# A change to a kernel

A Trainium2 kernel in raw Bass. Each change is traced through the code before it is run; then its result is given, and at the end why.

## The inputs

From the reference program:

~~~python
kernel_name = 'mk_decoder_preln_d2_seqx_r8_105e98'
~~~

The reference program's inputs, by name, type and shape:

~~~text
x: float32 [16, 128, 256]
ctx_1024: float32 [16, 128, 128]
mask_BxS2_bf1: bool [16, 128]
L0_attn_Wqkv: float32 [768, 256]
L0_attn_Wout: float32 [256, 256]
L0_xattn_Wq: float32 [256, 2048]
L0_xattn_Wk: float32 [128, 2048]
L0_xattn_Wv: float32 [128, 2048]
L0_xattn_Wo: float32 [2048, 256]
L0_xattn_gq: float32 [128]
L0_xattn_gk: float32 [128]
L0_ffn_router_weight: float32 [8, 256]
L0_ffn_sh_gate: float32 [1024, 256]
L0_ffn_sh_up: float32 [1024, 256]
L0_ffn_sh_down: float32 [256, 1024]
L0_ffn_r_gate: float32 [128, 256]
L0_ffn_r_up: float32 [128, 256]
L0_ffn_r_down: float32 [256, 128]
L1_attn_Wq: float32 [256, 256]
L1_attn_bq: float32 [256]
L1_attn_Wk: float32 [256, 64]
L1_attn_bk: float32 [64]
L1_attn_Wv: float32 [256, 64]
L1_attn_bv: float32 [64]
L1_attn_Wo: float32 [256, 256]
L1_attn_bo: float32 [256]
L1_xattn_Wq: float32 [256, 2048]
L1_xattn_Wk: float32 [128, 1024]
L1_xattn_Wv: float32 [128, 1024]
L1_xattn_Wo: float32 [2048, 256]
L1_ffn_gate_w: float32 [1024, 256]
L1_ffn_up_w: float32 [1024, 256]
L1_ffn_down_w: float32 [256, 1024]
~~~

## The kernel

This version passes the check below. Parts that the changes do not touch are left out, as marked.

~~~python
import numpy as np
import concourse.bass as bass
from concourse import mybir
from contextlib import ExitStack
F32 = mybir.dt.float32
BF16 = mybir.dt.bfloat16
F32R = mybir.dt.float32r
I32 = mybir.dt.int32
HIGH_BITS = -(1 << 12)
ALU = mybir.AluOpType
ACT = mybir.ActivationFunctionType
AX = mybir.AxisListType
P = 128
BATCHES = 16
PARTS = ((0, 0), (0, 1), (1, 0))
EMBED = 256
# ... lines 17 to 19 left out
def nonneg(count):
    return max(count, 0) if isinstance(count, int) else count
class Chain:
    def __init__(self, engine, sem, per):
        self.engine, self.sem, self.per = engine, sem, per
# ... lines 25 to 42 left out
class Core:
    def __init__(self, nc, ctx):
# ... lines 45 to 61 left out
        self.region = [ctx.enter_context(nc.sbuf_tensor("weights_even", [P, 10240], F32)), None]
        self.banks = [ctx.enter_context(nc.psum_tensor(f"bank{n}", [P, 512], F32)) for n in range(8)]
# ... lines 64 to 71 left out
class Layer:
    def __init__(self, core, n, name, ctx):
        self.parity, self.used = n % 2, 0
        self.core, self.nc, self.name, self.ctx = core, core.nc, name, ctx
# ... lines 76 to 86 left out
    def sbuf(self, name, shape, dtype=F32):
        return self.ctx.enter_context(self.nc.sbuf_tensor(f"{self.name}_{name}", shape, dtype))
    def sem(self, name):
        self.used += 1
        return self.core.semaphores[self.parity][self.used - 1]
    def clear_last_layers_semaphores(self, sp):
        last = [s.num for s in self.core.semaphores[1 - self.parity]]
# ... lines 94 to 99 left out
    def dve_normalise(self, dve, b):
        dve.wait_ge(self.hT_filled, nonneg(b))
        dve.tensor_scalar(self.h[:, :], self.core.batch_x(b), self.core.column(self.core.mean, b),
                          self.core.column(self.core.rstd, b), ALU.subtract, ALU.mult)\
# ... lines 104 to 127 left out
class Statistics:
    def __init__(self, layer, name, batches):
        self.core, self.batches = layer.core, batches
# ... lines 131 to 134 left out
    def dve(self, dve, first, k=1):
        core, columns = self.core, slice(first, first + self.batches)
        for j in range(self.batches):
            last = dve.bn_stats(self.stats[:, j, :], core.batch_x(first + j))
# ... lines 139 to 147 left out
    def pool_rstd(self, pool, first, k=1):
        core, columns = self.core, slice(first, first + self.batches)
# ... lines 150 to 191 left out
def load_weights(sp, core, n, dram, places=None, parts=2):
    columns = dram.shape[1]
    for k in range(parts):
        a, e = columns * k // parts, columns * (k + 1) // parts
        place = places[k] if places else core.region[n % 2][:, a:e]
        sp.dma_start(place[:, 0:e - a], dram[:, a:e], max_dma_last_dim=8192)\
# ... lines 198 to 201 left out
def left_to_next(b):
    return isinstance(b, int) and b >= LEFT_BY_ONE
def batch_there(b):
    return not isinstance(b, int) or 0 <= b < BATCHES
def causal_attention(nc, core, dram, weights, next_weights, high_weights, low_weights):
# ... lines 207 to 214 left out
    with ExitStack() as ctx:
        layer = Layer(core, n, "causal", ctx)
        sem, sbuf = layer.sem, layer.sbuf
        region = core.region[n]
        at = 0
        def place(columns, pattern=None, **sizes):
# ... lines 221 to 225 left out
        wqk = place(EC * 2 * EMBED, "p (c n) -> p c n", c=EC)
        wv, wo = (place(EC * EMBED, "p (c n) -> p c n", c=EC) for k in range(2))
# ... lines 228 to 233 left out
        qk_cos, qk_sin, qk = (place(2 * EMBED) for k in range(3))
        hT = [layer.hT, place(EC * P, "p (c t) -> p c t", c=EC)]
        qT_bf = [sbuf(f"qT_bf{s}", [P, EC, P], BF16) for s in range(2)]
        kT_bf = [sbuf(f"kT_bf{s}", [P, EC, 2, P], BF16) for s in range(2)]
        q_own = [place(EC * 2 * P, "p (c h t) -> p c h t", c=EC, h=2) for s in range(2)]
        kT = [place(EC * P, "p (c t) -> p c t", c=EC) for s in range(2)]
        values = [sbuf(f"values{s}", [P, HEADS, TILE]) for s in range(2)]
        maxima = [sbuf(f"maxima{s}", [P, SLOTS, PER], BF16) for s in range(2)]
        probs = place(SLOTS * PER * P, "p (g x) -> p g x", g=SLOTS)
        outT = place(PER * P, "p (m q) -> p m q", m=PER)
# ... lines 244 to 248 left out
        high_slice = [place(SLICE) for s in range(2)]
# ... lines 250 to 265 left out
        def chunk_at_end_of(t):
            return t + 3 if isinstance(t, int) and t + 3 in range(1, CHUNKS) else None
        def begins(b):
            return isinstance(b, int) and b < 2
# ... lines 270 to 285 left out
        def _(pool):
# ... lines 287 to 294 left out
            def mask_maxima(b, s, pair):
                for j in range(2):
# ... lines 297 to 300 left out
                    with nc.allow_low_precision("the maximum only shifts a softmax's exponents"):
                        pool.tensor_tensor(masked_maxima[g][:, :, :],
                                           maxima[s][:, g, :].unsqueeze(2).to_broadcast([P, PER, P]),
                                           later.unsqueeze(1).to_broadcast([P, PER, P]), ALU.subtract)\
                            .then_inc(maxima_masked, 1)
            def split_weights(b, s):
                part = slice_of(to_split, b)
                pool.wait_ge(weights_high, b + 1)
                pool.tensor_tensor(slice_of(low_weights, b), part, high_slice[s][:, :], ALU.subtract)\
                    .then_inc(weights_low, 1)
                pool.wait_ge(weights_low, b + 1)
                pool.tensor_tensor(slice_of(high_weights, b), part, slice_of(low_weights, b).bitcast(F32),
                                   ALU.subtract).then_inc(weights_split, 1)
# ... lines 314 to 402 left out
        def _(dve):
# ... lines 404 to 446 left out
            def take_high(b, s):
                if isinstance(b, int) and b == 0:
# ... lines 449 to 452 left out
            def step(t, s):
# ... lines 454 to 473 left out
                if isinstance(t, int) and t == 1:
# ... lines 475 to 477 left out
        def _(pe):
# ... lines 479 to 481 left out
            def scores(b, s, pair):
                if pair == 0:
                    if isinstance(b, int) and b == 0:
# ... lines 485 to 625 left out
def pool_round(pool, scratch, out, step, done):
    step(pool.tensor_tensor(scratch.scaled[:, :], scratch.scaled[:, :], scratch.rounder[:, :], ALU.add))
    step(pool.tensor_tensor(scratch.scaled[:, :], scratch.scaled[:, :], scratch.rounder[:, :], ALU.subtract))
# ... lines 629 to 636 left out
def there(i):
    return not isinstance(i, int) or 0 <= i < TOTAL_GROUPS
# ... lines 639 to 650 left out
def normed_cross_attention(nc, core, dram, next_weights, high_weights, low_weights):
# ... lines 652 to 656 left out
    with ExitStack() as ctx:
        layer = Layer(core, n, "cross1", ctx)
        sem, sbuf = layer.sem, layer.sbuf
# ... lines 660 to 666 left out
        probsT = [sbuf(f"{half}_probsT", [P, PER, P], F32R) for half in ("high", "low")]
        heads = [[sbuf(f"{half}_heads{x}", [P, PER, P], F32R) for half in ("high", "low")] for x in range(2)]
        wo_split = [sbuf(f"{half}_wo", [P, HEADS, EMBED], F32R) for half in ("high", "low")]
        context = [sbuf(f"context{s}", [P, P]) for s in range(2)]
        context_halves = [[sbuf(f"{half}_context{s}", [P, P], F32R) for half in ("high", "low")] for s in range(2)]
        high = [sbuf(f"high{s}", [P, EC + 1, P], F32R) for s in range(2)]
        low = [sbuf(f"low{s}", [P, EC + 1, P], F32R) for s in range(2)]
# ... lines 674 to 681 left out
        bank_q, bank_k, bank_qT, bank_kT, bank_scores, bank_probsT, bank_out, bank_y = core.banks
# ... lines 683 to 702 left out
        def fused_weights(k, half):
            return wo_split[half][:, 2 * k:2 * k + 2, :].rearrange("p h n -> p (h n)")
        def loads(b, s):
            return 16 * ((b - s) // 2 + 1) if isinstance(b, int) else (b - s) * 8 + 16
# ... lines 707 to 721 left out
        def _(pool):
# ... lines 723 to 745 left out
            def low_context(b, s):
                pool.wait_ge(context_high, b + 1)
                pool.tensor_tensor(context_halves[s][1][:, :], context[s][:, :],
                                   context_halves[s][0][:, :].bitcast(F32), ALU.subtract).then_inc(context_low, 1)
            def step(t, s):
                for g in range(GROUPS):
# ... lines 752 to 762 left out
                    if isinstance(i, int) and i == -1:
# ... lines 764 to 766 left out
        def _(act):
# ... lines 768 to 770 left out
            def copy_high(b, s):
# ... lines 772 to 774 left out
                act.activation(high[s][:, :, :], bank_kT[:, 0:EMBED + P].rearrange("p (c t) -> p c t", t=P),
# ... lines 776 to 840 left out
        def _(dve):
            def fused_lows(k):
                dve.wait_ge(fused_high, k + 1)
                dve.tensor_tensor(fused_weights(k, 1), fused_banks[k][:, :], fused_weights(k, 0).bitcast(F32),
                                  ALU.subtract).then_inc(fused_low, 1)
# ... lines 846 to 867 left out
            def make_low_heads(i, x):
                dve.wait_ge(heads_high, i + 1)
                dve.tensor_tensor(heads[x][1][:, :, :], four(bank_out), heads[x][0][:, :, :].bitcast(F32),
                                  ALU.subtract).then_inc(heads_low, 1)
            def make_low_probsT(i):
                dve.wait_ge(probsT_high, i + 1)
                dve.tensor_tensor(probsT[1][:, :, :], four(bank_probsT), probsT[0][:, :, :].bitcast(F32), ALU.subtract)\
# ... lines 875 to 883 left out
            def make_low(b, s):
                dve.wait_ge(high_ready, b + 1)
                dve.tensor_tensor(low[s][:, :, :], bank_kT[:, 0:EMBED + P].rearrange("p (c t) -> p c t", t=P),
                                  high[s][:, :, :].bitcast(F32), ALU.subtract).then_inc(halves_ready, 1)
# ... lines 888 to 892 left out
            def update_x(b):
                dve.wait_ge(added, GROUPS * (b + 1))
                dve.tensor_tensor(core.batch_x(b), core.batch_x(b), bank_y[:, 0:EMBED], ALU.add)\
# ... lines 896 to 900 left out
            def step(t, s):
                for g in range(GROUPS):
# ... lines 903 to 929 left out
                    if isinstance(i, int) and i == -1:
# ... lines 931 to 933 left out
        def _(pe):
# ... lines 935 to 954 left out
            def add_halves(out, s, chunks, first_column, g):
                jobs = [(c, a, b) for c in chunks for a, b in PARTS]
                for k, (c, a, b) in enumerate(jobs):
                    at = first_column + c % EC * HEADS * D + g * PER * D
                    half = (high, low)[a][s]
                    last = pe.matmul(out, half[:, c, :], split_weights[b][:, at:at + PER * D],
# ... lines 961 to 1000 left out
            def weigh_context(i, b, s, g):
# ... lines 1002 to 1005 left out
                for m, (a, c) in enumerate(PARTS):
                    last = pe.matmul(bank_out[:, :], context_halves[s][a][:, :],
                                     probsT[c][:, :, :].rearrange("p h q -> p (h q)"),
                                     start=(m == 0), stop=(m == len(PARTS) - 1))
                last.then_inc(out_filled, 1)
            def add_output(i, x, b, s, g):
# ... lines 1012 to 1014 left out
                jobs = [(g * PER + j, j, a, c) for j in range(PER) for a, c in PARTS]
                for m, (h, j, a, c) in enumerate(jobs):
                    last = pe.matmul(bank_y[:, 0:EMBED], heads[x][a][:, j, :], wo_split[c][:, h, :],
# ... lines 1018 to 1047 left out
def pair_there(p):
    return not isinstance(p, int) or 0 <= p < PAIRS
# ... lines 1050 to 1052 left out
INTER = 1024
GATE_UP_JOBS, TURNED_EARLY = 2 * EC * INTER // 512, 4
def gate_up_job(k):
    return k % (2 * EC) // EC, k % EC, k // (2 * EC)
def job_source(weights, k, i):
    w, c, half = gate_up_job(k)
    at = w * EC * INTER + (4 * half + i) * EMBED + c * P
    return weights[:, at:at + P]
def job_target(split, k):
    w, c, half = gate_up_job(k)
    at = w * EC * INTER + c * INTER + half * 512
    return split[:, at:at + 512]
def masked_cross_attention(nc, core, dram, next_weights, quantised_h, split):
# ... lines 1066 to 1076 left out
    with ExitStack() as ctx:
        layer = Layer(core, n, "cross4", ctx)
        sem, sbuf = layer.sem, layer.sbuf
# ... lines 1080 to 1091 left out
        wo_split = [sbuf(f"{half}_wo", [P, HEADS, EMBED], F32R) for half in ("high", "low")]
        areas = [region[:, k * JOBS * P:(k + 1) * JOBS * P] for k in range(6)]
        qT, probs, probsT = ([four(a) for a in areas[2 * k:2 * k + 2]] for k in range(3))
        heads = [[sbuf(f"{half}_heads{x}", [P, JOBS, P], F32R) for half in ("high", "low")] for x in range(2)]
        hT = [[sbuf(f"{half}_hT{s}", [P, EC, BOTH, P], F32R) for half in ("high", "low")] for s in range(2)]
# ... lines 1097 to 1123 left out
        bank_probsT, bank_out, bank_y = core.banks[4], core.banks[5], core.banks[6:8]
# ... lines 1125 to 1145 left out
        def fused_weights(k, half):
            if k < FUSED_QK:
                c, g = k // HEADS_PER_BANK, k % HEADS_PER_BANK
                return wqk_split[half][:, c, g * 512:(g + 1) * 512]
            h = (k - FUSED_QK) * 2
            return wo_split[half][:, h:h + 2, :].rearrange("p h n -> p (h n)")
        def pair_ahead(p):
            return pair_there(p) and (not isinstance(p, int) or BOTH * p < QUANTISED_AHEAD)
        def loads(p, s):
            return 16 * ((p - s) // 2 + 1) if isinstance(p, int) else (p - s) * 8 + 16
# ... lines 1156 to 1175 left out
        def _(pool):
# ... lines 1177 to 1186 left out
            def round_h(q, part):
# ... lines 1188 to 1192 left out
                elif part == 1:
                    pool.wait_ge(h_round_chain, base + 1)
                    pool.tensor_tensor(scaled[:, :], scaled[:, :], rounder[:, :], ALU.subtract)\
# ... lines 1196 to 1313 left out
        def _(dve):
# ... lines 1315 to 1317 left out
            dve.tensor_scalar(key_bias[:, :], core.mask[:, :], 1.0, -NEG, ALU.subtract, ALU.mult)\
# ... lines 1319 to 1359 left out
            def make_low_hT(b, s, k):
                dve.wait_ge(high_ready, b + 1)
                dve.tensor_tensor(hT[s][1][:, :, k, :], bank_h[:, 0:EMBED].rearrange("p (c t) -> p c t", c=EC),
                                  hT[s][0][:, :, k, :].bitcast(F32), ALU.subtract).then_inc(low_ready, 1)
            for k in range(FUSED):
                dve.wait_ge(fused_high, k + 1)
                dve.tensor_tensor(fused_weights(k, 1), core.banks[FUSED_BANKS[k]][:, :],
                                  fused_weights(k, 0).bitcast(F32), ALU.subtract).then_inc(fused_low, 1)
                if k in TURNED_AFTER:
                    make_low_hT(TURNED_AFTER.index(k), 0, TURNED_AFTER.index(k))
            def make_low_heads(i, x):
                dve.wait_ge(heads_high, i + 1)
                dve.tensor_tensor(heads[x][1][:, :, :], four(bank_out), heads[x][0][:, :, :].bitcast(F32),
                                  ALU.subtract).then_inc(heads_low, 1)
# ... lines 1374 to 1385 left out
            def scale_slice(b, k):
                if isinstance(b, int) and b == 0:
# ... lines 1388 to 1391 left out
            def update_x(b, p, s, k):
                dve.wait_ge(added, GROUPS * (p + 1))
                dve.tensor_tensor(core.batch_x(b), core.batch_x(b), bank_y[s][:, k * EMBED:(k + 1) * EMBED],
# ... lines 1395 to 1399 left out
            def make_low_late_weights():
                for k in range(TURNED_EARLY):
                    dve.wait_ge(turned_high, k + 1)
                    dve.tensor_tensor(job_target(split[1], k), core.banks[k][:, :], job_target(split[0], k).bitcast(F32),
                                      ALU.subtract).then_inc(turned_low, 1)
# ... lines 1405 to 1447 left out
        def _(pe):
# ... lines 1449 to 1479 left out
            def project_q(i, p, s, g):
# ... lines 1481 to 1485 left out
                jobs = [(c, a, b) for c in range(EC) for a, b in PARTS]
# ... lines 1487 to 1524 left out
            def add_output(i, x, p, s, g):
# ... lines 1526 to 1528 left out
                jobs = [(k, j, a, b) for k in range(BOTH) for j in range(PER) for a, b in PARTS]
                for m, (k, j, a, b) in enumerate(jobs):
                    last = pe.matmul(bank_y[s][:, k * EMBED:(k + 1) * EMBED], heads[x][a][:, k * PER + j, :],
# ... lines 1532 to 1567 left out
def gated_mlp(nc, core, dram, next_weights):
    n = 2
    INTER, EXPERTS = 1024, 8
    TILES = INTER // P + 1
    QUAD = 4
    QUADS = BATCHES // QUAD
    LAST = TILES - 1
    PER_TILE = 2 * EC * P + EMBED
    ROUTER_AT = TILES * PER_TILE
    COLUMNS = ROUTER_AT + EC * EXPERTS
    STRIP = 32
    with ExitStack() as ctx:
        layer = Layer(core, n, "mlp", ctx)
        sem, sbuf = layer.sem, layer.sbuf
        region = core.region[n % 2]
        split_weights = [sbuf(f"{name}_weights", [P, ROUTER_AT], F32R) for name in ("high", "low")]
# ... lines 1584 to 1587 left out
        hT = [sbuf(f"{name}_hT", [P, EC, QUAD * P], F32R) for name in ("high", "low")]
# ... lines 1589 to 1591 left out
        halves = [[sbuf(f"{name}_inner{s}", [P, QUAD * P], F32R) for name in ("high", "low")] for s in range(2)]
# ... lines 1593 to 1595 left out
        gap, ratio, both, share, weight_half = (sbuf(f"router{k}", [P, QUAD]) for k in range(5))
        bank_h, bank_y = core.banks[0:2], core.banks[6:8]
# ... lines 1598 to 1615 left out
        def downs(i):
            q, k = divmod(i, TILES)
# ... lines 1618 to 1625 left out
        def _(pool):
            def low_inner(i):
                pool.wait_ge(inner_high, i + 1)
                pool.wait_ge(tile_down, downs(i - 2))
                pool.tensor_tensor(halves[i % 2][1][:, :], inner[i % 2][:, :],
                                   halves[i % 2][0][:, :].bitcast(F32), ALU.subtract).then_inc(inner_low, 1)
# ... lines 1632 to 1637 left out
            for q in range(QUADS):
                for k in range(TILES):
                    low_inner(TILES * q + k)
# ... lines 1641 to 1645 left out
        def _(act):
# ... lines 1647 to 1652 left out
            def high_h(q):
                for c in range(EC):
                    act.wait_ge(layer.hT_filled, EC * q + c + 1)
                    act.wait_ge(tile_filled, TILES * q)
# ... lines 1657 to 1675 left out
            for q in range(QUADS):
                for k in range(TILES):
                    i = TILES * q + k
# ... lines 1679 to 1685 left out
                    if q == 0 and k + 2 < TILES:
# ... lines 1687 to 1689 left out
            high_inner(TILES * QUADS - 1)
        @block.vector
        def _(dve):
            share_step = Chain(dve, share_chain, 3)
            tail_step = Chain(dve, layer.tail_chain, STATISTICS_STEPS)
            def low_weights(k):
                dve.wait_ge(weights_high, k + 1)
                dve.tensor_tensor(of_tile(split_weights[1], k), of_tile(region, k),
                                  of_tile(split_weights[0], k).bitcast(F32), ALU.subtract).then_inc(weights_low, 1)
            def normalise(q, j):
# ... lines 1700 to 1703 left out
                dve.tensor_scalar(h[:, j, :], core.batch_x(b), core.column(core.mean, b), core.column(core.rstd, b),
                                  ALU.subtract, ALU.mult).then_inc(layer.h_ready, 1)
            def low_h(q):
                for c in range(EC):
                    dve.wait_ge(high_ready, EC * q + c + 1)
                    dve.tensor_tensor(hT[1][:, c, :], bank_h[c][:, :], hT[0][:, c, :].bitcast(F32), ALU.subtract)\
# ... lines 1710 to 1720 left out
            def best_two(q):
# ... lines 1722 to 1728 left out
                dve.tensor_tensor(gap[:, :].unsqueeze(2), top[:, :, 1:2], top[:, :, 0:1], ALU.subtract)\
# ... lines 1730 to 1738 left out
            def add_routed(q):
                dve.wait_ge(tile_down, downs(TILES * q))
# ... lines 1741 to 1744 left out
            def update_x(q):
                for j in range(QUAD):
                    dve.wait_ge(tile_down, DOWN_STEPS * q + LAST + j // 2 * 2 + 2)
                    dve.wait_ge(routed_added, QUAD * q + j + 1)
                    dve.scalar_tensor_tensor(core.batch_x(QUAD * q + j), y_of(bank_y, j), 0.5, x_routed[:, j, :],
# ... lines 1750 to 1769 left out
            dve.tensor_tensor(router_side(1), router, router_side(0).bitcast(F32), ALU.subtract)
# ... lines 1771 to 1773 left out
            for q in range(QUADS):
                for k in range(TILES):
                    gate(TILES * q + k)
# ... lines 1777 to 1792 left out
                    if q == 0 and k + 2 < TILES:
# ... lines 1794 to 1798 left out
        def _(pe):
# ... lines 1800 to 1807 left out
            def route_strips(q):
# ... lines 1809 to 1812 left out
                jobs = [(half, c) for half in range(2) for c in range(EC)]
                for m, (half, c) in enumerate(jobs):
                    last = pe.matmul(bank_h[0][0:STRIP, :], router_sides[:, c, :], hT[half][:, c, :],
# ... lines 1816 to 1825 left out
            def gate_and_up(i, k):
                if i < TILES:
                    pe.wait_ge(weights_low, k + 1)
                pe.wait_ge(inner_ready, nonneg(i - 1))
                jobs = [(c, a, b) for c in range(EC) for a, b in PARTS]
# ... lines 1831 to 1836 left out
            def down(q, k):
                i = TILES * q + k
                at = k * PER_TILE + 2 * EC * P
                pe.wait_ge(inner_low, i + 1)
                if k == 0:
                    pe.wait_ge(top_ready, q + 1)
                if k == 1:
                    pe.wait_ge(layer.x_updated, QUAD * q)
                for j in range(QUAD):
                    for m, (a, b) in enumerate(PARTS):
                        if k == 0:
                            start, stop = m == 0, m == len(PARTS) - 1
                        else:
                            start, stop = k == 1 and m == 0 and j % 2 == 0, k == LAST and m == len(PARTS) - 1
                        last = pe.matmul(y_of(bank_h if k == 0 else bank_y, j),
                                         halves[i % 2][a][:, j * P:(j + 1) * P], split_weights[b][:, at:at + EMBED],
                                         start=start, stop=stop, skip_group_check=(k > 0))
                    if k == LAST or j == QUAD - 1:
                        last.then_inc(tile_down, 1)
            turn_h(0)
            for q in range(QUADS):
                route_strips(q)
                for k in range(TILES):
                    gate_and_up(TILES * q + k, k)
                    if k == 0:
                        add_strips(q)
                    if q > 0 and k == 0:
                        down(q - 1, LAST)
                    if k >= 2 and k < LAST:
                        down(q, k - 2)
                if q + 1 < QUADS:
                    turn_h(q + 1)
                down(q, LAST - 2)
                down(q, LAST - 1)
            down(QUADS - 1, LAST)
def grouped_attention(nc, core, dram, next_weights):
# ... lines 1873 to 1881 left out
    with ExitStack() as ctx:
        layer = Layer(core, n, "grouped", ctx)
        sem, sbuf = layer.sem, layer.sbuf
# ... lines 1885 to 1925 left out
        def values_of(s, first, width):
            tiles = values[s].rearrange("p (i x) -> p i x", i=EC)[:, :, 0:P]
            return tiles.rearrange("p i (j e) -> p i j e", e=TILE)[:, :, :, first:first + width]
# ... lines 1929 to 1941 left out
        def _(pool):
# ... lines 1943 to 1968 left out
            def step(t, s):
# ... lines 1970 to 1978 left out
                if isinstance(t, int) and t == -1:
# ... lines 1980 to 1982 left out
        def _(act):
# ... lines 1984 to 2045 left out
            def step(t, s):
# ... lines 2047 to 2049 left out
                if batch_there(t + 2) and not (isinstance(t, int) and t == -2):
# ... lines 2051 to 2066 left out
                if isinstance(t, int) and t == -2:
# ... lines 2068 to 2076 left out
                if isinstance(t, int) and t == 1:
# ... lines 2078 to 2080 left out
        def _(dve):
            heads_step = Chain(dve, heads_chain, 1)
            tail_step = Chain(dve, layer.tail_chain, STATISTICS_STEPS)
            def row_maxima(b, s, c, pair):
                dve.wait_ge(scores_filled, GROUPS * b + SLOTS * c + 2 * pair + 2)
                if isinstance(b, int) and b == 0 and c == 0 and pair == 0:
# ... lines 2087 to 2126 left out
            def step(t, s):
# ... lines 2128 to 2143 left out
                if isinstance(t, int) and t == -1:
                    left.dve(dve, LEFT_BY_QUAD)
                if isinstance(t, int) and t == 1:
# ... lines 2147 to 2150 left out
        def _(pe):
# ... lines 2152 to 2192 left out
            def weigh_values(b, s, c):
                pe.wait_ge(probs_ready, GROUPS * b + SLOTS * (c + 1))
                if c == 0:
                    if isinstance(b, int) and b == 0:
# ... lines 2197 to 2244 left out
            def step(t, s):
# ... lines 2246 to 2262 left out
                if batch_there(t + 1):
                    scores(t + 1, 1 - s, 0, 0)
                if batch_there(t):
                    scores_transposed(t, s, 1)
                if batch_there(t + 1):
                    scores(t + 1, 1 - s, 0, 1)
                    pe.wait_ge(v_ready, t + 2)
                if batch_there(t - 2):
                    pe.wait_ge(layer.x_updated, t - 1)
                if batch_there(t + 2):
                    turn_h(t + 2)
                if isinstance(t, int) and t == -2:
                    project_bias()
                if batch_there(t - 1):
                    turn_heads(t - 1)
                if batch_there(t):
                    weigh_values(t, s, 0)
                if batch_there(t + 1):
                    turn_maxima(t + 1, 1 - s, 0)
                    scores(t + 1, 1 - s, 1, 0)
            batches(pe, step)
def mx_mlp(nc, core, dram, out, quantised_h, split):
    n = 5
    TILES = INTER // P
    HALVES = INTER // 512
    WEIGHT_JOBS = 3 * EC * INTER // 512
    SCALE_STEPS = 5
    VERY_LAST, PIECES = BATCHES - 1, 2
    PIECE = INTER // HALVES // PIECES
    TILES_A_PIECE = PIECE // P
    with ExitStack() as ctx:
        layer = Layer(core, n, "mx", ctx)
        sem, sbuf = layer.sem, layer.sbuf
        raw = core.region[n % 2]
        w_down = core.region[1 - n % 2][:, 0:EC * INTER].rearrange("p (i n) -> p i n", i=TILES)
        w_gate, w_up = ([w[:, k * EC * INTER:(k + 1) * EC * INTER].rearrange("p (c n) -> p c n", c=EC) for w in split]
                        for k in range(2))
        hT = [sbuf(f"{name}_hT", [P, EC, P], F32R) for name in ("high", "low")]
        scratch = [Scratch(layer, f"inner{j}", INTER // HALVES) for j in range(HALVES)]
        scratch_h = Scratch(layer, "h", EMBED)
        normed = sbuf("normed", [P, EMBED])
        normed_ready = sem("normed_ready")
# ... lines 2305 to 2311 stand in the diff
        weight_banks = [core.banks[k] for k in (5, 6, 7, 3)]
        last_banks = [bank_turn[1], bank_h]
        scale_chain, inner_scaled = sem("scale_chain"), sem("inner_scaled")
        round_chain, inner_rounded = sem("pool_chain"), sem("inner_rounded")
        h_chain, h_scaled, h_pool_chain, h_done = sem("h_chain"), sem("h_scaled"), sem("h_pool_chain"), sem("h_done")
# ... lines 2317 to 2323 stand in the diff
        stored = [sem(f"stored{s}") for s in range(2)]
        left = Statistics(layer, "left", BATCHES - LEFT_BY_PAIR)
        block = ctx.enter_context(nc.Block())
        def late(t):
            return QUANTISED_AHEAD + t - 2 if isinstance(t, int) and 2 <= t < 2 + BATCHES - QUANTISED_AHEAD else None
        def batches(engine, step):
            for t in range(4):
                step(t, t % 2)
            for t in range(4, BATCHES - 3, 2):
                step(t, 0)
                step(t + 1, 1)
            for t in range(BATCHES - 2, BATCHES + 3):
                step(t, t % 2)
        @block.sync
        def _(sp):
            def step(t, s):
                if batch_there(t - 3):
                    sp.wait_ge(result_ready, nonneg(t - 2))
                    sp.dma_start(out[bass.ds(t - 3, 1), :, :].rearrange("b p e -> (b p) e"), result[1 - s][:, :])\
                      .then_inc(stored[1 - s], 16)
            batches(sp, step)
            for s in range(2):
                sp.wait_ge(stored[s], 16 * BATCHES // 2)
        @block.gpsimd
        def _(pool):
            inner_step = Chain(pool, round_chain, 2 * HALVES)
            h_step = Chain(pool, h_pool_chain, 2)
            def round_h(b):
                h_step.start(b - QUANTISED_AHEAD)
                pool.wait_ge(h_scaled, b - QUANTISED_AHEAD + 1)
                pool_round(pool, scratch_h, batch_of(quantised_h, b), h_step, h_done)
            def round_inner(b, s):
                inner_step.start(b)
                pool.wait_ge(innerT_filled, nonneg(HALVES * (b - 1)))
                for j in range(HALVES if b != VERY_LAST else HALVES - 1):
                    pool.wait_ge(inner_scaled, HALVES * b + j + 1)
                    pool_round(pool, scratch[j], inner_q[s][:, j * 512:(j + 1) * 512], inner_step, inner_rounded)
            left.pool_rstd(pool, LEFT_BY_PAIR)
            def step(t, s):
                if late(t) is not None:
                    round_h(late(t))
                if batch_there(t - 1):
                    round_inner(t - 1, 1 - s)
            batches(pool, step)
        @block.scalar
        def _(act):
            def normalise(b):
                act.wait_ge(shift_ready, 1)
                act.wait_ge(h_scaled, b - QUANTISED_AHEAD)
                act.activation(normed[:, :], core.batch_x(b), ACT.Identity, bias=core.column(shift, b),
                               scale=core.column(core.rstd, b)).then_inc(normed_ready, 1)
            def fetch_h(b):
                if isinstance(b, int) and b >= QUANTISED_AHEAD:
                    act.wait_ge(h_done, b - QUANTISED_AHEAD + 1)
                act.wait_ge(layer.hT_filled, nonneg(b))
                act.activation(layer.h[:, :], batch_of(quantised_h, b), ACT.Copy).then_inc(layer.h_ready, 1)
            def turned_to_sbuf(jobs):
                for k in jobs:
                    act.wait_ge(weights_filled, k - TURNED_EARLY + 1)
                    if k < GATE_UP_JOBS:
                        act.activation(job_target(split[0], k), weight_banks[k - TURNED_EARLY][:, :], ACT.Copy)\
                           .then_inc(weights_ready, 1)
                    else:
# ... lines 2387 to 2392 stand in the diff
                act.activation(silu[j][:, :], bank_gate[j][:, :], ACT.Silu).then_inc(silu_ready, 1)
# ... lines 2394 to 2400 stand in the diff
                act.wait_ge(half_filled, nonneg(HALVES * b))
                act.activation(hT[0][:, :, :], bank_h[:, 0:EMBED].rearrange("p (c t) -> p c t", c=EC), ACT.Copy)\
                   .then_inc(high_ready, 1)
# ... lines 2404 to 2410 stand in the diff
            def step(t, s):
                if isinstance(t, int) and t == 1:
                    turned_to_sbuf(range(TURNED_EARLY, GATE_UP_JOBS))
                for j in range(HALVES):
                    if batch_there(t - 1):
                        silu_of_gate(HALVES * (t - 1) + j, j)
                    if batch_there(t - 2) and (t - 2, j) != (VERY_LAST, 1):
                        copy_innerT(t - 2, j)
                if t - 2 == VERY_LAST:
                    for k in range(PIECES):
                        copy_last_piece(k)
                if isinstance(t, int) and t == 1:
                    turned_to_sbuf(range(GATE_UP_JOBS, WEIGHT_JOBS))
                if batch_there(t):
                    copy_high(t)
                if late(t + 1) is not None:
# ... lines 2427 to 2432 stand in the diff
            inner_step = Chain(dve, scale_chain, SCALE_STEPS * HALVES)
            h_step = Chain(dve, h_chain, SCALE_STEPS)
            def scale_h(b):
                dve.wait_ge(normed_ready, b - QUANTISED_AHEAD + 1)
                dve.wait_ge(h_done, b - QUANTISED_AHEAD)
                h_step.start(b - QUANTISED_AHEAD)
                dve_scale(dve, core, normed[:, :], scratch_h, h_step, h_scaled)
            def gate(i, j):
                dve.wait_ge(silu_ready, i + 1)
                dve.tensor_tensor(bank_gate[j][:, :], silu[j][:, :], bank_up[j][:, :], ALU.mult)\
                   .then_inc(inner_ready, 1)
                dve.wait_ge(inner_ready, i + 1)
            def scale_inner(i, j):
                dve.wait_ge(inner_rounded, nonneg(i - HALVES + 1))
                dve_scale(dve, core, bank_gate[j][:, :], scratch[j], inner_step, inner_scaled)
            def round_last_half():
                dve.wait_ge(inner_scaled, HALVES * BATCHES)
                dve.wait_ge(innerT_filled, HALVES * (VERY_LAST - 1))
                for k in range(PIECES):
                    part = slice(k * PIECE, (k + 1) * PIECE)
                    blocks = slice(k * PIECE // BLOCK, (k + 1) * PIECE // BLOCK)
                    scaled, rounder = scratch[1].scaled[:, part], scratch[1].rounder[:, part]
                    dve.tensor_tensor(scaled, scaled, rounder, ALU.add).then_inc(last_chain, 1)
                    dve.wait_ge(last_chain, 2 * k + 1)
                    dve.tensor_tensor(scaled, scaled, rounder, ALU.subtract).then_inc(last_chain, 1)
                    dve.wait_ge(last_chain, 2 * k + 2)
                    dve.tensor_tensor(inner_q[VERY_LAST % 2][:, 512 + k * PIECE:512 + (k + 1) * PIECE]
                                      .rearrange("p (b k) -> p b k", k=BLOCK),
                                      scaled.rearrange("p (b k) -> p b k", k=BLOCK),
                                      scratch[1].scale[:, blocks].unsqueeze(2)
                                      .to_broadcast([P, PIECE // BLOCK, BLOCK]), ALU.mult).then_inc(last_rounded, 1)
            def make_low(b):
                dve.wait_ge(high_ready, b + 1)
                dve.tensor_tensor(hT[1][:, :, :], bank_h[:, 0:EMBED].rearrange("p (c t) -> p c t", c=EC),
                                  hT[0][:, :, :].bitcast(F32), ALU.subtract).then_inc(low_ready, 1)
            def add_to_x(b, s):
                dve.wait_ge(layer.y_filled, b + 1)
                dve.wait_ge(stored[s], nonneg(16 * (b // 2) if isinstance(b, int) else (b - s) * 8))
                dve.tensor_tensor(result[s][:, :], bank_y[:, 0:EMBED], core.batch_x(b), ALU.add)\
                   .then_inc(result_ready, 1)
            left.dve(dve, LEFT_BY_PAIR)
            def make_low_weights():
                for k in range(TURNED_EARLY, GATE_UP_JOBS):
# ... lines 2476 to 2489 stand in the diff
                    inner_step.start(t - 1)
                    for j in range(HALVES):
                        i = HALVES * (t - 1) + j
# ... lines 2493 to 2504 stand in the diff
            def turn_weights(jobs):
                for k in jobs:
                    for i in range(4):
                        last = pe.transpose(weight_banks[k - TURNED_EARLY][:, i * P:(i + 1) * P], job_source(raw, k, i),
                                            core.ident[:, :])
                    last.then_inc(weights_filled, 1)
            def turn_down(jobs):
                for k in jobs:
                    pe.wait_ge(weights_ready, k - TURNED_EARLY - 1)
                    for i in range(4):
                        tile, c = 2 * (k - GATE_UP_JOBS) + i // EC, i % EC
                        at = 2 * EC * INTER + c * INTER + tile * P
                        last = pe.transpose(bank_turn[k % 2][:, i * P:(i + 1) * P], raw[:, at:at + P], core.ident[:, :])
                    last.then_inc(weights_filled, 1)
            turn_weights((4, 5))
            def project(b, j):
                pe.wait_ge(low_ready, b + 1)
                pe.wait_ge(scale_chain, nonneg(SCALE_STEPS * (HALVES * (b - 1) + j) + 4))
                jobs = [(c, x, y) for c in range(EC) for x, y in PARTS]
                for bank, weights in ((bank_gate[j], w_gate), (bank_up[j], w_up)):
                    for m, (c, x, y) in enumerate(jobs):
                        last = pe.matmul(bank[:, :], hT[x][:, c, :], weights[y][:, c, j * 512:(j + 1) * 512],
                                         start=(m == 0), stop=(m == len(jobs) - 1))
# ... lines 2528 to 2534 stand in the diff
                last.then_inc(innerT_filled, 1)
            def turn_h(b):
                pe.wait_ge(low_ready, nonneg(b))
                pe.wait_ge(layer.h_ready, b + 1)
                for c in range(EC):
                    last = pe.transpose(bank_h[:, c * P:(c + 1) * P], layer.h[:, c * P:(c + 1) * P], core.ident[:, :])
                last.then_inc(layer.hT_filled, 1)
            def down(b):
# ... lines 2543 to 2555 stand in the diff
                half = TILES // HALVES
                def tiles_of(k):
# ... lines 2558 to 2563 stand in the diff
                    last.then_inc(last_turned, 1)
                turn_inner(VERY_LAST, s, 0)
                pe.wait_ge(result_ready, VERY_LAST)
                pe.wait_ge(innerT_ready, HALVES * VERY_LAST + 1)
                down_tiles(range(half // 2))
                turn_piece(0)
                down_tiles(range(half // 2, half))
                turn_piece(1)
                for k in range(PIECES):
                    pe.wait_ge(last_copied, k + 1)
                    last = down_tiles(tiles_of(k))
# ... lines 2575 to 2580 stand in the diff
                    if isinstance(t, int) and t == 1 and j == 1:
# ... lines 2582 to 2587 stand in the diff
                    turn_down(range(GATE_UP_JOBS, WEIGHT_JOBS))
                if batch_there(t):
# ... lines 2590 to 2599 stand in the diff
def rotary_tables(tokens, head_dim):
    f32 = np.float32
    inverse = f32(1.0) / f32(10000.0) ** (np.arange(0, head_dim, 2, dtype=f32) / f32(head_dim))
    angles = np.outer(np.arange(tokens, dtype=f32), inverse)
    angles = np.concatenate([angles, angles], axis=-1).astype(f32)
    sign = np.where(np.arange(head_dim) % 2 == 0, -1, 1).astype(f32)
    return [evens_first(a) for a in (np.cos(angles).astype(f32), np.sin(angles).astype(f32) * sign)]
def constants():
    p, f = np.arange(P)[:, None], np.arange(P)[None, :]
    cosine, sine = rotary_tables(P, 16)
    later = np.where(f > p, NEG, 0)
    rows_of_parity = p % 32 // 16 == np.arange(2)[None, :]
    return {
        "identity": np.eye(P, dtype=np.float32),
        "causal_constants": np.concatenate([cosine, sine, later, rows_of_parity], axis=1)
                              .astype(np.float32),
    }
def chunks(w):
    k, n = w.shape
    return w.reshape(k // P, P, n).transpose(1, 0, 2).reshape(P, -1)
def by_head(w):
    k, n = w.shape
    return w.reshape(k, n // P, P).transpose(2, 1, 0).reshape(P, -1)
def per_query_head(w):
    return np.repeat(w.reshape(*w.shape[:-1], 8, 1, 8), 4, axis=-2).reshape(*w.shape[:-1], -1)
def by_slot(w):
    return w.reshape(2, 4, 2, 16, -1).transpose(0, 2, 1, 3, 4).reshape(w.shape)
def by_tile(w):
    return w.reshape(2, 4, 4, 8, -1).transpose(1, 0, 2, 3, 4).reshape(w.shape)
def by_inner_tile(gate, up, down):
    tiles = [slice(k, k + P) for k in range(0, gate.shape[0], P)]
    return [part for t in tiles for part in (chunks(gate[t].T), chunks(up[t].T), chunks(down[:, t].T))]
def packed_weights(v):
    wqkv = v["L0_attn_Wqkv"]
    wq, wk, wv = wqkv.reshape(3, EMBED, EMBED)
    layers = [
        [chunks(np.concatenate([evens_first(wq.T), evens_first(wk.T)], axis=1)), chunks(wv.T),
         chunks(by_slot(v["L0_attn_Wout"].T))],
        [chunks(v["L0_xattn_Wq"]), v["L0_xattn_Wk"], by_head(v["L0_xattn_Wv"]), chunks(v["L0_xattn_Wo"])],
        by_inner_tile(v["L0_ffn_r_gate"], v["L0_ffn_r_up"], v["L0_ffn_r_down"])
        + by_inner_tile(v["L0_ffn_sh_gate"], v["L0_ffn_sh_up"], v["L0_ffn_sh_down"])
        + [chunks(v["L0_ffn_router_weight"].T)],
# ... lines 2642 to 2651 left out
        core = Core(nc, ctx)
# ... lines 2653 to 2693 left out
~~~

## The check

Each version is built for the chip and then run in the instruction-level simulator with its race detector on. The run must end, and the outputs must be finite and agree with the reference within bounds. A version can fail by a data race, a semaphore race, a deadlock, NaN or inf, wrong values, a read of memory that it has not written, or a refusal by the build. The simulator fills memory that was never written with NaN and refuses most reads of bytes that still belong to an earlier tile.

## Change 1, to the kernel above

~~~diff
--- before.py
+++ after.py
@@ -2305,7 +2305,9 @@
         shift = sbuf("shift", [P, BATCHES])
         silu = [sbuf(f"silu{j}", [P, 512]) for j in range(HALVES)]
         inner_q = [sbuf(f"inner_q{s}", [P, INTER]) for s in range(2)]
-        innerT = sbuf("innerT", [P, TILES, P])
+        last_innerT = sbuf("last_innerT", [P, TILES, P])
+        innerT = [sbuf(f"{half}_innerT", [P, TILES, P], F32R) for half in ("high", "low")]
+        down_split = [sbuf(f"{half}_down", [P, TILES, EMBED], F32R) for half in ("high", "low")]
         result = [sbuf(f"result{s}", [P, EMBED]) for s in range(2)]
         bank_h, bank_turn, bank_y = core.banks[0], core.banks[5:7], core.banks[7]
         bank_gate, bank_up = [core.banks[1], core.banks[3]], [core.banks[2], core.banks[4]]
@@ -2317,7 +2319,8 @@
         weights_filled, weights_ready, weights_low = sem("weights_filled"), sem("weights_ready"), sem("weights_low")
         shift_ready, high_ready, low_ready = sem("shift_ready"), sem("high_ready"), sem("low_ready")
         half_filled, silu_ready, inner_ready = sem("half_filled"), sem("silu_ready"), sem("inner_ready")
-        innerT_filled, innerT_ready = sem("innerT_filled"), sem("innerT_ready")
+        innerT_filled, innerT_ready, innerT_low = sem("innerT_filled"), sem("innerT_ready"), sem("innerT_low")
+        down_high, down_low = sem("down_high"), sem("down_low")
         last_chain, last_rounded = sem("last_chain"), sem("last_rounded")
         last_turned, last_copied = sem("last_turned"), sem("last_copied")
         result_ready = sem("result_ready")
@@ -2387,6 +2390,10 @@
                         m = 2 * (k - GATE_UP_JOBS)
                         act.activation(w_down[:, m:m + 2, :].rearrange("p i n -> p (i n)"), bank_turn[k % 2][:, :],
                                        ACT.Copy).then_inc(weights_ready, 1)
+            def copy_high_down():
+                act.wait_ge(weights_ready, WEIGHT_JOBS - TURNED_EARLY)
+                for m in range(0, TILES, 2):
+                    act.activation(down_split[0][:, m:m + 2, :], w_down[:, m:m + 2, :], ACT.Copy).then_inc(down_high, 1)
             def silu_of_gate(i, j):
                 act.wait_ge(half_filled, i + 1)
                 act.wait_ge(inner_ready, nonneg(i - HALVES + 1))
@@ -2394,7 +2401,8 @@
             def copy_innerT(b, j):
                 act.wait_ge(innerT_filled, HALVES * b + j + 1)
                 act.wait_ge(layer.y_filled, nonneg(b))
-                act.activation(innerT[:, 4 * j:4 * j + 4, :], bank_turn[j].rearrange("p (i t) -> p i t", i=4),
+                place = last_innerT if b == VERY_LAST else innerT[0]
+                act.activation(place[:, 4 * j:4 * j + 4, :], bank_turn[j].rearrange("p (i t) -> p i t", i=4),
                                ACT.Copy).then_inc(innerT_ready, 1)
             def copy_high(b):
                 act.wait_ge(layer.hT_filled, b + 1)
@@ -2404,7 +2412,7 @@
             def copy_last_piece(k):
                 act.wait_ge(last_turned, k + 1)
                 first = TILES // HALVES + TILES_A_PIECE * k
-                act.activation(innerT[:, first:first + TILES_A_PIECE, :],
+                act.activation(last_innerT[:, first:first + TILES_A_PIECE, :],
                                last_banks[k][:, 0:PIECE].rearrange("p (i t) -> p i t", t=P),
                                ACT.Copy).then_inc(last_copied, 1)
             fetch_h(0)
@@ -2427,6 +2435,8 @@
                     normalise(late(t + 1))
                 if batch_there(t + 1):
                     fetch_h(t + 1)
+                if isinstance(t, int) and t == 1:
+                    copy_high_down()
             batches(act, step)
         @block.vector
         def _(dve):
@@ -2476,14 +2486,23 @@
                     dve.wait_ge(weights_ready, k - TURNED_EARLY + 1)
                     dve.tensor_tensor(job_target(split[1], k), weight_banks[k - TURNED_EARLY][:, :],
                                       job_target(split[0], k).bitcast(F32), ALU.subtract).then_inc(weights_low, 1)
+            def make_low_down():
+                for k in range(WEIGHT_JOBS - GATE_UP_JOBS):
+                    dve.wait_ge(down_high, k + 1)
+                    dve.tensor_tensor(down_split[1][:, 2 * k:2 * k + 2, :].rearrange("p i n -> p (i n)"),
+                                      w_down[:, 2 * k:2 * k + 2, :].rearrange("p i n -> p (i n)"),
+                                      down_split[0][:, 2 * k:2 * k + 2, :].rearrange("p i n -> p (i n)").bitcast(F32),
+                                      ALU.subtract).then_inc(down_low, 1)
+            def make_low_innerT(b, j):
+                dve.wait_ge(innerT_ready, HALVES * b + j + 1)
+                dve.tensor_tensor(innerT[1][:, 4 * j:4 * j + 4, :], bank_turn[j].rearrange("p (i t) -> p i t", i=4),
+                                  innerT[0][:, 4 * j:4 * j + 4, :].bitcast(F32), ALU.subtract).then_inc(innerT_low, 1)
             def step(t, s):
                 if isinstance(t, int) and t == 1:
                     make_low_weights()
                     dve.wait_ge(left.rstd_ready, 1)
                     dve.scalar_tensor_tensor(shift[:, LEFT_BY_PAIR:], core.mean[:, LEFT_BY_PAIR:], -1.0,
                                              core.rstd[:, LEFT_BY_PAIR:], ALU.mult, ALU.mult).then_inc(shift_ready, 1)
-                if batch_there(t - 3) and t - 3 != VERY_LAST - 1:
-                    add_to_x(t - 3, 1 - s)
                 if late(t) is not None:
                     scale_h(late(t))
                 if batch_there(t - 1):
@@ -2493,12 +2512,22 @@
                         gate(i, j)
                         if j == 1 and batch_there(t):
                             make_low(t)
+                        if j == 1 and batch_there(t - 2):
+                            make_low_innerT(t - 2, j)
                         scale_inner(i, j)
+                        if j == 0 and batch_there(t - 2):
+                            make_low_innerT(t - 2, j)
+                        if j == 0 and batch_there(t - 3):
+                            add_to_x(t - 3, 1 - s)
                     if t - 1 == VERY_LAST:
                         add_to_x(t - 2, s)
                         round_last_half()
                 elif batch_there(t):
                     make_low(t)
+                if t - 3 == VERY_LAST:
+                    add_to_x(t - 3, 1 - s)
+                if isinstance(t, int) and t == 1:
+                    make_low_down()
             batches(dve, step)
         @block.tensor
         def _(pe):
@@ -2528,7 +2557,7 @@
                 last.then_inc(half_filled, 1)
             def turn_inner(b, s, j):
                 pe.wait_ge(inner_rounded, HALVES * b + j + 1)
-                pe.wait_ge(innerT_ready, nonneg(HALVES * (b - 1) + j + 1))
+                pe.wait_ge(innerT_low, nonneg(HALVES * (b - 1) + j + 1))
                 for m in range(4 * j, 4 * j + 4):
                     last = pe.transpose(bank_turn[j][:, m % 4 * P:(m % 4 + 1) * P], inner_q[s][:, m * P:(m + 1) * P],
                                         core.ident[:, :])
@@ -2543,13 +2572,15 @@
                 pe.wait_ge(result_ready, nonneg(b))
                 for m in range(TILES):
                     if m % 4 == 0:
-                        pe.wait_ge(innerT_ready, HALVES * b + m // 4 + 1)
-                    last = pe.matmul(bank_y[:, 0:EMBED], innerT[:, m, :], w_down[:, m, :],
-                                     start=(m == 0), stop=(m == TILES - 1))
+                        pe.wait_ge(innerT_low, HALVES * b + m // 4 + 1)
+                    for x, y in PARTS:
+                        last = pe.matmul(bank_y[:, 0:EMBED], innerT[x][:, m, :], down_split[y][:, m, :],
+                                         start=(m == 0 and (x, y) == PARTS[0]),
+                                         stop=(m == TILES - 1 and (x, y) == PARTS[-1]))
                 last.then_inc(layer.y_filled, 1)
             def down_tiles(tiles):
                 for m in tiles:
-                    last = pe.matmul(bank_y[:, 0:EMBED], innerT[:, m, :], w_down[:, m, :],
+                    last = pe.matmul(bank_y[:, 0:EMBED], last_innerT[:, m, :], w_down[:, m, :],
                                      start=(m == 0), stop=(m == TILES - 1))
                 return last
             def last_batch(s):
@@ -2558,6 +2589,7 @@
                     return range(half + TILES_A_PIECE * k, half + TILES_A_PIECE * (k + 1))
                 def turn_piece(k):
                     pe.wait_ge(last_rounded, k + 1)
+                    pe.wait_ge(innerT_low, HALVES * VERY_LAST)
                     for i, m in enumerate(tiles_of(k)):
                         last = pe.transpose(last_banks[k][:, i * P:(i + 1) * P], inner_q[s][:, m * P:(m + 1) * P],
                                             core.ident[:, :])
@@ -2575,6 +2607,7 @@
                 last.then_inc(layer.y_filled, 1)
             def step(t, s):
                 if t - 2 == VERY_LAST:
+                    down(t - 3)
                     last_batch(s)
                     return
                 for j in range(HALVES):
@@ -2582,6 +2615,10 @@
                         pe.wait_ge(weights_low, GATE_UP_JOBS - TURNED_EARLY)
                     if batch_there(t - 1):
                         project(t - 1, j)
+                    if j == 0 and batch_there(t - 3) and t - 3 != VERY_LAST:
+                        if isinstance(t, int) and t == 3:
+                            pe.wait_ge(down_low, WEIGHT_JOBS - GATE_UP_JOBS)
+                        down(t - 3)
                     if batch_there(t - 2):
                         turn_inner(t - 2, s, j)
                 if isinstance(t, int) and t == 1:
@@ -2590,10 +2627,6 @@
                     turn_h(t)
                 if isinstance(t, int) and t == 0:
                     turn_weights((6, 7))
-                if batch_there(t - 2):
-                    if isinstance(t, int) and t == 2:
-                        pe.wait_ge(weights_ready, WEIGHT_JOBS - TURNED_EARLY)
-                    down(t - 2)
             batches(pe, step)
 def evens_first(a):
     return a.reshape(*a.shape[:-1], -1, 8, 2).swapaxes(-1, -2).reshape(a.shape)
~~~

### Trace

1. Hunks in diff order.
 - Tensors: `innerT` becomes an F32R pair; `last_innerT` (F32) and the pair `down_split` are new.
 - Semaphores: `innerT_low`, `down_high`, `down_low`.
 - ACT: `copy_high_down` splits `w_down`; `copy_innerT` and `copy_last_piece` send batch 15 to `last_innerT`; the call comes at the end of t = 1.
 - DVE: `make_low_down` and `make_low_innerT` are new; `add_to_x` moves behind half 0, with a tail call for batch 15.
 - PE: `turn_inner` waits on `innerT_low`; `down` does three products per tile; `down_tiles` reads `last_innerT`; `turn_piece` gains a wait; `down(t - 3)` replaces `down(t - 2)`, and step 17 starts with `down(14)`.

2. Constants. EC = 2, INTER = 1024, TILES = 8, HALVES = 2, GATE_UP_JOBS = 8, WEIGHT_JOBS = 12, TURNED_EARLY = 4. The trips are t = 0..3, then pairs 4..13, then 14..18, all Python integers. `b == VERY_LAST` is therefore decided when the kernel is traced.

3. Down weights. `weights_ready` gets 4 increments for jobs 4..7 and 4 for jobs 8..11. `act.wait_ge(weights_ready, WEIGHT_JOBS - TURNED_EARLY)` asks for 8, so every `w_down` piece has landed before ACT reads it back. The loop `range(0, TILES, 2)` makes 4 `down_high` increments, and DVE waits for 1..4. DVE makes 4 `down_low` increments, and PE asks for 12 - 8 = 4 at t = 3 before `down(0)`. Both halves of all 8 tiles are written before the first read. `w_down` itself stays intact for `down_tiles`.

4. Can the end of step 1 block? ACT reaches `copy_high_down` after `fetch_h(2)`, which needs `hT_filled` 2 from PE's `turn_h(1)` in step 1. DVE reaches `make_low_down` after both gates of batch 0 and `make_low(1)`. The ACT work ahead of the copies needs DVE only for items earlier in step 1, such as `shift_ready`. No wait points at DVE's step 2.

5. First trip of the new pipeline, t = 2. PE runs `project(1, 0)`, then `turn_inner(0, 0)`, which needs `inner_rounded` 1 and `innerT_low` 0. ACT runs `silu_of_gate(2, 0)`, then `copy_innerT(0, 0)`, which needs `innerT_filled` 1 and `y_filled` 0. DVE runs gate 2 and scale 2, then `make_low_innerT(0, 0)`, which needs `innerT_ready` 1. In half 1, DVE runs gate 3, `make_low(2)`, `make_low_innerT(0, 1)`, then scale 3. `make_low(2)` needs `copy_high(2)`, which follows ACT's j loop and needs PE's `turn_h(2)`. PE reaches that after `project(1, 1)` and `turn_inner(0, 1)`. These need `scale_chain` 9 and `inner_rounded` 2, both products of step 1's scaling. No cycle.

6. Next trip, t = 3. `down(0)` needs `down_low` 4, `innerT_low` 1 and 2, and `result_ready` 0, all met from DVE steps 1 and 2. It raises `y_filled` to 1. `copy_innerT(1, 0)` waits for that 1 before overwriting `innerT[0]`. DVE's low copy waits for `innerT_ready` 3, behind that same ACT copy, so `innerT[1]` is also written after `down(0)` has finished. `add_to_x(0, 0)` waits for `y_filled` 1. PE issues `down(0)` ahead of `turn_inner(1, 0)`, so ACT's copy cannot hold it up.

7. Middle trip, t = 10. `down(7)` asks for `innerT_low` 15 and 16, made in DVE step 9, and `result_ready` 7, made by `add_to_x(6)` in DVE step 9. `turn_inner(8, 0)` asks for `innerT_low` 15 and `turn_inner(8, 1)` for 16. Each low read follows ACT's read of the same bank, so the wait covers both readers before PE rewrites it. ACT and DVE do not collide there, because `dve.wait_ge(innerT_ready, HALVES * b + j + 1)` separates them.

8. Bank 7. Does the delayed output open a window? The next `down` waits for `result_ready` b, so the previous DVE read has ended, and `add_to_x` waits for `y_filled` b + 1. The earlier weight use of bank 7 ended by `weights_low`, ahead of `down_low` on DVE. The 24 matmuls have one start, at m = 0 with the first part, and one stop, at m = 7 with the last. All are consecutive on PE and alone in the bank. The Trainium skill states that PE matmuls start and complete in program order.

9. Last trips. At t = 16, PE runs `down(13)` with `innerT_low` 28 and `result_ready` 13. DVE runs `add_to_x(13, 1)`, makes `innerT_low` 29 and 30, then waits in `add_to_x(14, 0)` for `y_filled` 15. At t = 17, PE runs `down(14)`, needing 29, 30 and `result_ready` 14, all supplied before DVE's wait. That gives `y_filled` 15, and DVE goes on to `round_last_half`. `last_batch` waits for `result_ready` 15 from `add_to_x(14)`. Every link runs forward.

10. Final batch. `turn_inner(15, s, 0)` asks for `innerT_low` 29. `turn_piece` asks for `HALVES * VERY_LAST` = 30, the exact total, so bank 6 is free of DVE's batch-14 read. `copy_innerT(15, 0)` writes tiles 0..3 of `last_innerT`, and PE waits for `innerT_ready` 31. The pieces write tiles 4..5 and 6..7, behind `last_copied` 1 and 2. At t = 18, `add_to_x(15, 1)` runs once, because the j-loop call is inside `batch_there(t - 1)`. PE at 18 is excluded by `t - 3 != VERY_LAST`. Batches 0..13 are added at t = 3..16, 14 at 16 and 15 at 18, so there is no omission or duplicate.

11. Operand legality. `make_low_innerT` has one PSUM input and one SBUF input on DVE; the Trainium skill's PSUM page allows at most one tensor input from PSUM. `make_low_down` reads two SBUF tensors, both starting at partition 0, so the different-quadrant hang does not apply. Shapes: [128, 4, 128] on all three sides for a half; 512 columns for each pair of tiles. The new matmul takes F32R on both sides; the last batch takes F32 on both sides. No new DMA or Pool access exists.

12. Same-engine hazards on DVE. `gate` still waits for its own `inner_ready` before scaling. The inserted subtractions read PSUM and ACT's output, not a just-written DVE result. `shift`, the chains and the parity of `result` keep their waits. Each new semaphore is raised by one engine only.

13. Numerics. `PARTS` gives high·high, high·low and low·high, with the lows taken against the unrounded F32 sources `bank_turn` and `w_down`. Only low·low is dropped. The final batch keeps plain F32.

14. Resources. Growth is 2 × 4096 + 2 × 8192 = 24576 bytes per partition, since `last_innerT` stands in for the old `innerT`. The total includes the odd region, the split weights, `quantised_h` and scratch sizes whose lines are left out, so it cannot be formed. Three semaphores come from a list whose length is left out as well. These two points stay open without evidence of overflow.

15. Weighing. The riskiest access is the low read of `bank_turn` with its write to `innerT[1]` while `down` lags by one batch. It is closed by `act.wait_ge(layer.y_filled, nonneg(b))` ahead of `innerT_ready`, and by `pe.wait_ge(innerT_low, ...)` in `turn_inner`. The traced waits and counts agree to the last trip, so a pass is expected; unseen capacity is the remaining risk.

Verdict before the run: it passes the check (chance of passing: 86 in 100).

### Result

The version passed the check. It also gave the right result on a Trainium2 chip.

## Why change 1 passed

A near version failed with a data race:

~~~text
PsumBankConflict: PSUM bank conflict (core 0): DVE READ(bank5) and the earlier Activation READ(bank5) both use PSUM bank 5, partitions 0-31, and nothing orders them: the earlier instruction is Activation instruction #2002 and engine DVE is only synchronized with Activation instructions through #2001.
Prior Instruction I-22959 : ACT Activation out=[dt.float32@weights_even_set:[[10240, 128], [1, 512]]] in=[dt.float32@bank5_set:[[512, 128], [1, 512]], 0, 1, 0] func=ActivationFunctionType.Copy  update:S[layer_odd_16]++1
[cut]
~~~

From that version to this one (the hunks that bear on the fault; 5 others are left out):

~~~diff
--- before.py
+++ after.py
@@ -2389,8 +2389,10 @@
                     else:
                         m = 2 * (k - GATE_UP_JOBS)
-                        act.activation(down_split[0][:, m:m + 2, :].rearrange("p i n -> p (i n)"), bank_turn[k % 2][:, :],
-                                       ACT.Copy).then_inc(down_high, 1)
                         act.activation(w_down[:, m:m + 2, :].rearrange("p i n -> p (i n)"), bank_turn[k % 2][:, :],
                                        ACT.Copy).then_inc(weights_ready, 1)
+            def copy_high_down():
+                act.wait_ge(weights_ready, WEIGHT_JOBS - TURNED_EARLY)
+                for m in range(0, TILES, 2):
+                    act.activation(down_split[0][:, m:m + 2, :], w_down[:, m:m + 2, :], ACT.Copy).then_inc(down_high, 1)
             def silu_of_gate(i, j):
                 act.wait_ge(half_filled, i + 1)
@@ -2487,5 +2491,5 @@
                     dve.wait_ge(down_high, k + 1)
                     dve.tensor_tensor(down_split[1][:, 2 * k:2 * k + 2, :].rearrange("p i n -> p (i n)"),
-                                      bank_turn[k % 2][:, :],
+                                      w_down[:, 2 * k:2 * k + 2, :].rearrange("p i n -> p (i n)"),
                                       down_split[0][:, 2 * k:2 * k + 2, :].rearrange("p i n -> p (i n)").bitcast(F32),
                                       ALU.subtract).then_inc(down_low, 1)
~~~

The fragile place is splitting the down weights while `bank_turn` is shared by PE, ACT and DVE.

In the near version ACT read one bank twice per job: first into `down_split[0]`, raising `down_high`, then into `w_down`, raising `weights_ready`. DVE waited only for `down_high` and then read `bank_turn[k % 2]`, so nothing ordered it against ACT's second read. The message matches: the earlier ACT Copy reads bank 5 and writes 512 columns of `weights_even`, which is `w_down`. DVE is synchronized through #2001, likely the `down_split` copy just before #2002.

The deciding rule is that two engines must not access one PSUM bank and quadrant together, even read with read. It comes from the message and from the Trainium skill's PSUM page.

Here `act.wait_ge(weights_ready, WEIGHT_JOBS - TURNED_EARLY)` waits for all 8 copies, `copy_high_down` reads `w_down`, and `make_low_down` subtracts from `w_down` after `down_high`. DVE leaves the bank out of this path and is ordered behind the last bank read.

DVE's read of `bank_turn` in `make_low_innerT` waits for `innerT_ready`, raised by ACT's only copy of that half. PE's rewrite waits for `innerT_low`.

The trace in hindsight. The forecast was right. Step 3 decided the down path: 8 `weights_ready` increments are met before ACT rereads `w_down`, and `down_high` then releases DVE. Step 7 closed the shared read of `bank_turn` in `make_low_innerT`. No step that the verdict rests on proved false. Step 9 misplaces one item: at t = 16 `make_low_innerT(14, 0)` raises `innerT_low` to 29 before `add_to_x(13, 1)`, not after it; both still precede DVE's wait in `add_to_x(14, 0)`.

Step 3 did not remark that DVE's operand being `w_down` keeps it off the bank. The handover of bank 5 from job 10 to `turn_inner(0, s, 0)` was not traced either. It closes because `project(1, 0)` waits for `low_ready` 2, which follows `copy_high(1)` behind ACT's weight copies.

Step 14 rested on left-out lines; the pass settles that the space and the three semaphores suffice.

To carry over. When a PSUM bank's contents are copied twice by one engine and another engine is released by the first copy's semaphore, check whether the released engine reads that bank while the second copy may still run; reading a finished SBUF copy takes it off the bank.
